# A change to a kernel

A Trainium2 kernel in raw Bass. Each change is traced through the code before it is run; then its result is given, and at the end why.

## The inputs

From the reference program:

~~~python
kernel_name = 'mk_xattn_ffn_d1_seqx_r2_272f84'
~~~

The reference program's inputs, by name, type and shape:

~~~text
x: float32 [2, 1024, 2048]
ctx_4096: float32 [2, 2048, 2048]
L0_xattn_x1_scale: float32 [1]
L0_xattn_x1_zp: float32 [1]
L0_xattn_x2_scale: float32 [1]
L0_xattn_x2_zp: float32 [1]
L0_ffn_W_base: float32 [2048, 2048]
L0_ffn_b_base: float32 [2048]
L0_ffn_W_router: float32 [8, 2048]
L0_ffn_lora_A: float32 [8, 16, 2048]
L0_ffn_lora_B: float32 [8, 2048, 16]
~~~

## The kernel

This version passes the check below. Parts that the changes do not touch are left out, as marked.

~~~python
import concourse.bass as bass
from concourse import mybir
from contextlib import ExitStack
FP32 = mybir.dt.float32
FP16 = mybir.dt.float16
I32 = mybir.dt.int32
U8 = mybir.dt.uint8
ALU = mybir.AluOpType
ACT = mybir.ActivationFunctionType
AX = mybir.AxisListType
P = 128
BATCH = 2
TOKENS = 1024
D = 2048
KT = D // P
JT = D // P
CH = 512
NC = TOKENS // CH
TT = TOKENS // P
E, R = 8, 16
AR = E * R + E
AR1 = AR + 1
EPS = 1e-5
ROUND = 1.5 * 2.0 ** 23
SQRT_D = 46.0
SCALING = 2.0
HALF = KT // 2
PAIRS = KT // 2
STEPS = BATCH * JT
ROWS = BATCH * TT
EXPONENT = 0x7F800000
def xattn_ffn(nc, x, xT, ctx, s1, z1, s2, z2, w_t, w_n, bias, ar, b_t, outT):
    es = ExitStack()
    with es:
        base = (nc.sbuf_base + 31) // 32 * 32
        at = {"top": base}
        def take(name, nbytes):
            at[name] = at["top"]
            at["top"] += (nbytes + 31) // 32 * 32
            return at[name]
        def place(name, shape, dtype, offset):
            return nc.alloc_sbuf_tensor_at(name, shape, dtype, offset=offset)
        def small(name, shape, dtype=FP32):
            n = 1
            for d in shape[1:]:
                n *= d
            return place(name, shape, dtype, take(name, n * (2 if dtype == FP16 else 4)))
        XB = [take(f"xb{b}", JT * 2 * TOKENS * 2) for b in range(BATCH)]
        Q = take("q", KT * TOKENS * 2)
        C = take("c", 2 * KT * P * 4)
        CR = take("cr", 2 * KT * P * 2)
        CU = take("cu", 2 * KT * P)
        ACC = take("acc", TOKENS * 4)
        XT = take("xt", 3 * TOKENS * 4)
        x2p = [place(f"x2p{b}", [P, JT, 2, TOKENS], FP16, XB[b]) for b in range(BATCH)]
        q1T = [place("q1T0", [P, KT, TOKENS], FP16, XB[1]), place("q1T1", [P, KT, TOKENS], FP16, Q)]
        ROW_AT = [XB[0], XB[1] + KT * TOKENS * 2]
        ROW_SLOTS = [4, 2]
        rows = [[place(f"rows{b}_{s}", [P, D], FP32, ROW_AT[b] + s * D * 4) for s in range(ROW_SLOTS[b])] for b in range(BATCH)]
        q1u = [[place(f"q1u{b}_{s}", [P, D], U8, ROW_AT[b] + ROW_SLOTS[b] * D * 4 + s * D) for s in range(2)] for b in range(BATCH)]
        q1w = [[place(f"q1w{b}_{s}", [P, D // 2], FP16, ROW_AT[b] + ROW_SLOTS[b] * D * 4 + s * D) for s in range(2)] for b in range(BATCH)]
        ar_f = place("ar_f", [P, KT, AR], FP32, ROW_AT[1] + 2 * D * 4 + 2 * D)
        ctx_f = [place(f"ctx_f{s}", [P, KT * P], FP32, C + s * KT * P * 4) for s in range(2)]
        ctx_u = [place(f"ctx_u{s}", [P, KT * P], U8, CU + s * KT * P) for s in range(2)]
        ctx_q = [place(f"ctx_q{s}", [P, KT, P], FP16, CR + s * KT * P * 2) for s in range(2)]
        xt = [place(f"xt{s}", [P, TOKENS], FP32, XT + s * TOKENS * 4) for s in range(3)]
        acc = place("acc", [P, TOKENS], FP32, ACC)
        ar_p = [small(f"ar_p{s}", [P, KT, AR1], FP16) for s in range(2)]
# ... lines 69 to 71 left out
        hwT = [place(f"hwT{h}", [P, BATCH * TOKENS], FP16, C + h * BATCH * TOKENS * 2) for h in range(2)]
        shiftB = place("shiftB", [P, BATCH * TOKENS], FP32, C + BATCH * TOKENS * 4)
        rstdB = place("rstdB", [P, BATCH * TOKENS], FP32, CR)
        meanB = place("meanB", [P, BATCH * TOKENS], FP32, CU)
        gt = place("gt", [P, TT, E, E], FP32, XT)
        eq = place("eq", [P, TT, E, E], FP32, XT + CH * 4)
        cent = place("cent", [P, TT, E, R], FP32, XT + 2 * CH * 4)
        u = [place(f"u{s}", [P, CH], FP32, XT + s * CH * 4) for s in range(4)]
        sq = place("sq", [P, CH], FP32, XT + 4 * CH * 4)
        TAIL = XT + 5 * CH * 4
# ... lines 82 to 85 left out
        ones16 = small("ones16", [P, P], FP16)
# ... lines 87 to 92 left out
        par = small("par", [P, 25])
        asum = small("asum", [P, AR])
        nat = small("nat", [P, 2, BATCH * TT])
        nv = small("nv", [P, BATCH, 8, TT])
        natT = small("natT", [3 * TT, BATCH, P])
        bnd = small("bnd", [P, TT])
        red = small("red", [P, 4])
        spread = small("spread", [P, 2 * P])
        colt = small("colt", [P, 2])
        lower = small("lower", [P, E, E])
        logit = small("logit", [P, TT, E])
        rank = small("rank", [P, TT, E])
        ex = small("ex", [P, TT, E])
        tile1 = small("tile1", [P, 2, TT])
        bias_s = small("bias_s", [P, JT])
        wst = small("wst", [P, 2, 8])
        w_max = small("w_max", [P, 2])
        w_exp = small("w_exp", [P, 2, 2])
        wsc = small("wsc", [P, 2, 2, 2])
# ... lines 112 to 115 left out
        def pc(i):
            return par[:, i:i + 1]
        S1, Z1, S2, Z2 = pc(0), pc(1), pc(2), pc(3)
        IS1, IS2, C1, C2, D1, D2 = pc(4), pc(5), pc(6), pc(7), pc(8), pc(9)
        RC1, RC2, LO1, HI1, LO2, HI2 = pc(10), pc(11), pc(12), pc(13), pc(14), pc(15)
        S12, ND1S, ND2S, DDS, YB = pc(16), pc(17), pc(18), pc(19), pc(20)
# ... lines 122 to 125 left out
        pair = [es.enter_context(nc.psum_tensor(f"pair{i}", [P, 2 * CH], FP32)) for i in range(4)]
        bank = [pair[i // 2][:, (i % 2) * CH:(i % 2 + 1) * CH] for i in range(8)]
        scratch = nc.dram_tensor("scratch", [8, P], FP32, kind="Internal").ap()
        nat_rows = nc.dram_tensor("nat_rows", [BATCH, 3, TOKENS], FP32, kind="Internal").ap()
        def sem(name):
            return es.enter_context(nc.semaphore(name))
        par_landed = sem("par_landed")
# ... lines 133 to 142 left out
        q1T_copied = sem("q1T_copied")
# ... lines 144 to 148 left out
        ctx_bytes = sem("ctx_bytes")
        ctx_ready = sem("ctx_ready")
        col_ready = sem("col_ready")
        col_taken = sem("col_taken")
        xt_landed = [sem(f"xt_landed{s}") for s in range(3)]
        xt_ready = sem("xt_ready")
        y_ready = sem("y_ready")
        x2_done = sem("x2_done")
        hi_done = sem("hi_done")
        sq_done = sem("sq_done")
        lo_done = sem("lo_done")
        acc_done = sem("acc_done")
        stat_ready = sem("stat_ready")
        ln_shift = sem("ln_shift")
        ar_landed = sem("ar_landed")
# ... lines 164 to 202 left out
        g_taken = sem("g_taken")
        u_step = sem("u_step")
        u_ready = sem("u_ready")
        stored = [sem(f"stored{s}") for s in range(4)]
        MEAN, VE, STD, RS, RSX, MR, SH, NSM = range(8)
        H_BANKS = [[4, 5, 0], [1, 2, 3]]
        def h_tile(b, t):
            return bank[H_BANKS[b][t // 3]][:, (t % 3) * AR1:(t % 3 + 1) * AR1]
        def nat_bank(b):
            return bank[(7, 5)[b]]
        def h_turned_bank(b, c):
            return bank[(4, 5)[c] if b == 0 else (1, 2)[c]]
        def lora_bank(c):
            return bank[(0, 3)[c % 2]]
        block = es.enter_context(nc.Block())
        @block.sync
        def _(sp):
            def load_rows(T):
                b = T // TT
                s, use = T % ROW_SLOTS[b], (T % TT) // ROW_SLOTS[b]
                if use:
                    sp.wait_ge(q1_bytes, T - ROW_SLOTS[b] + 1)
                sp.dma_start(rows[b][s][:, :], x[T, :, :]).then_inc(rows_landed[b][s], 16)
            def load_ctx(n):
                if n >= 2:
                    sp.wait_ge(ctx_bytes, n - 1)
                sp.dma_start(ctx_f[n % 2][:, :], ctx[n // JT, n % JT, :, :, :].rearrange("p k n -> p (k n)")).then_inc(ctx_landed[n % 2], 16)
            def load_xt(n):
                if n >= 3:
                    sp.wait_ge(sq_done, n - 2)
                    sp.wait_ge(lo_done, n - 2)
                b, j = n // JT, n % JT
                sp.dma_start(xt[n % 3][:, :], xT[j * P:(j + 1) * P, b * TOKENS:(b + 1) * TOKENS]).then_inc(xt_landed[n % 3], 16)
            load_rows(0)
            for i, src in enumerate((s1, z1, s2, z2)):
                sp.dma_start(par[:, i:i + 1], src.rearrange("(a b) -> a b", a=1).to_broadcast([P, 1])).then_inc(par_landed, 16)
            sp.dma_start(bias_s[:, :], bias).then_inc(par_landed, 16)
            for T in range(1, 4):
                load_rows(T)
            load_ctx(0)
            load_rows(4)
            load_ctx(1)
            for T in range(5, TT):
                load_rows(T)
            for n in range(3):
                load_xt(n)
            load_ctx(2)
            load_ctx(3)
            load_rows(TT)
            load_rows(TT + 1)
            sp.dma_start(ar_f[:, :, :], ar).then_inc(ar_landed, 16)
            for n in range(STEPS):
                if n + 4 < STEPS:
                    load_ctx(n + 4)
                if n % 2 and n // 2 + 2 < TT:
                    load_rows(TT + n // 2 + 2)
                if n + 3 < STEPS:
                    load_xt(n + 3)
            def settle():
                sp.wait_ge(par_landed, 16 * 5)
            def load_w(j, before):
                for s in range(2):
                    if before is not None:
                        sp.wait_ge(w_summed, 2 * before - 1 + s)
                    settle()
                    sp.dma_start(w_r[s][:, :], w_n[bass.ds(j * P, P), s * (D // 2):(s + 1) * (D // 2)]).then_inc(wr_landed[s], 16)
                for s in range(2):
                    if before is not None:
                        sp.wait_ge(w_lo, 2 * before - 1 + s)
                    settle()
                    sp.dma_start(w_f[s][:, :, :],
                                 w_t[bass.ds(j, 1), :, s * HALF:(s + 1) * HALF, :].rearrange("a p k o -> (a p) k o")
                                 ).then_inc(wf_landed[s], 16)
            def load_b(j, slot, before):
                if before is not None:
                    sp.wait_ge(b_step, before)
                settle()
                sp.dma_start(b_f[slot][:, :], b_t[:, bass.ds(j * P, P)]).then_inc(b_landed[slot], 16)
            sp.wait_ge(y_ready, STEPS)
            load_w(0, None)
            load_b(0, 0, None)
            load_b(1, 1, None)
            def spread_rows(b):
                sp.wait_ge(nat_copied, b + 1)
                sp.dma_start(nat_rows[b].rearrange("m (t p) -> (m t) p", p=P), natT[:, b, :]).then_inc(nat_out, 16)
                sp.wait_ge(nat_out, 16 * (b + 1))
                for m, dst in enumerate((rstdB, meanB, shiftB)):
                    sp.dma_start(dst[:, b * TOKENS:(b + 1) * TOKENS],
                                 nat_rows[b, m:m + 1, :].to_broadcast([P, TOKENS])).then_inc(spread_landed[b], 16)
# ... lines 292 to 312 left out
            for c in range(4):
                sp.wait_ge(stored[c], 16 * JT)
        @block.scalar
        def _(act):
            A = nc.scalar
            act.wait_ge(par_step, 8)
            def ln_std_of(T):
                act.wait_ge(ln_var, T + 1)
                A.activation(std1[:, T:T + 1], lnt[:, T % 2, 0:1], ACT.Sqrt).then_inc(ln_std, 1)
            def ln_bytes_of(T):
                b = T // TT
                act.wait_ge(ln_scale, T + 1)
                if T % TT >= 2:
                    act.wait_ge(q1_turned, T - 1)
                A.activation(q1u[b][T % 2][:, :].rearrange("p (m k e) -> p m e k", e=2, k=P),
                             rows[b][T % ROW_SLOTS[b]][:, :].rearrange("p (m e k) -> p m e k", e=2, k=P), ACT.Identity,
                             bias=lnt[:, T % 2, 5:6], scale=lnt[:, T % 2, 4:5]).then_inc(q1_bytes, 1)
            def ln_copy(T):
                b, t = T // TT, T % TT
                act.wait_ge(q1_turned, T + 1)
                A.activation(q1T[b][:, :, t * P:(t + 1) * P].rearrange("p (m e) t -> p m e t", e=2),
                             bank[4 + T % 2].bitcast(U8).rearrange("p (m t e) -> p m e t", m=PAIRS, e=2),
                             ACT.Identity, bias=LO1).then_inc(q1T_copied, 1)
            def ctx_bytes_of(n):
                act.wait_ge(ctx_landed[n % 2], 16 * (n // 2 + 1))
                if n >= 2:
                    act.wait_ge(ctx_ready, n - 1)
                A.activation(ctx_u[n % 2][:, :], ctx_f[n % 2][:, :], ACT.Identity, bias=Z2, scale=IS2).then_inc(ctx_bytes, 1)
            def xt_of(n):
                act.wait_ge(col_ready, max(n + 1, 2))
                A.activation(colt[:, n % 2:n % 2 + 1], bank[6][:, n % 2:n % 2 + 1], ACT.Copy, scale=ND1S).then_inc(col_taken, 1)
                act.wait_ge(xt_landed[n % 3], 16 * (n // 3 + 1))
                act.wait_ge(col_taken, n + 1)
                A.activation(xt[n % 3][:, :], xt[n % 3][:, :], ACT.Identity, bias=colt[:, n % 2:n % 2 + 1]).then_inc(xt_ready, 1)
            def hi_of(n):
                b, j = n // JT, n % JT
                act.wait_ge(x2_done, n + 1)
                if j == 0:
                    act.wait_ge(xscale_ready, b + 1)
                A.activation(x2p[b][:, j, 0, :], xt[n % 3][:, :], ACT.Copy, scale=xs[:, b, 0:1]).then_inc(hi_done, 1)
            def sq_of(n):
                A.activation(pair[n % 2][:, :], xt[n % 3][:, :], ACT.Square).then_inc(sq_done, 1)
            ln_std_of(0)
            for T in range(TT):
                if T + 1 < TT:
                    ln_std_of(T + 1)
                ln_bytes_of(T)
                if T >= 1:
                    ln_copy(T - 1)
                if T in (2, 4):
                    ctx_bytes_of(T // 2 - 1)
            ln_copy(TT - 1)
            for n in range(STEPS):
                T = TT + n // 2
                if n == 3:
                    ln_copy(TT)
                if n % 2 == 0 and n >= 4 and T <= ROWS:
                    ln_copy(T - 1)
                xt_of(n)
                if n + 2 < STEPS:
                    ctx_bytes_of(n + 2)
                if n % 2 and T < ROWS:
                    ln_bytes_of(T)
                hi_of(n)
                sq_of(n)
                if n % 2 == 0 and T < ROWS:
                    ln_std_of(T)
                if n == JT + 5:
                    act.wait_ge(ar_scaled, 1)
                    A.activation(ar_p[0][:, :, 0:AR], ar_f[:, :, :], ACT.Copy, scale=asc[:, 0:1]).then_inc(ar_hi, 1)
            def w_sums(j):
                for s in range(2):
                    act.wait_ge(wr_landed[s], 16 * (j + 1))
                    act.wait_ge(w_step, 4 * j + 1 + s)
                    A.activation(w_r[s][:, :], w_r[s][:, :], ACT.Copy, accum_out=wst[:, s, 1:2]).then_inc(w_summed, 1)
# ... lines 388 to 411 left out
        def _(dve):
            V = nc.vector
# ... lines 414 to 428 left out
            def ln_scale_of(T):
                s = T % 2
                dve.wait_ge(ln_std, T + 1)
                V.reciprocal(lnt[:, s, 1:2], std1[:, T:T + 1]).then_inc(ln_newton, 1)
                dve.wait_ge(ln_newton, 3 * T + 1)
                V.tensor_scalar(lnt[:, s, 2:3], lnt[:, s, 1:2], lnt[:, s, 1:2], lnt[:, s, 0:1], ALU.mult, ALU.mult).then_inc(ln_newton, 1)
                dve.wait_ge(ln_newton, 3 * T + 2)
                V.tensor_scalar(lnt[:, s, 3:4], lnt[:, s, 2:3], -0.5, 1.5, ALU.mult, ALU.add).then_inc(ln_newton, 1)
                dve.wait_ge(ln_newton, 3 * T + 3)
                V.scalar_tensor_tensor(lnt[:, s, 4:5], lnt[:, s, 3:4], lnt[:, s, 1:2], IS1, ALU.mult, ALU.mult)
                V.scalar_tensor_tensor(lnt[:, s, 6:7], lnt[:, s, 3:4], lnt[:, s, 1:2], NIS1, ALU.mult, ALU.mult).then_inc(ln_shift, 1)
                dve.wait_ge(ln_shift, T + 1)
                V.scalar_tensor_tensor(lnt[:, s, 5:6], mv[s][:, 0:1], lnt[:, s, 6:7], Z1, ALU.mult, ALU.add).then_inc(ln_scale, 1)
            def bound(b):
                m = mean1[:, b * TT:(b + 1) * TT]
                v = 6 * b
                V.scalar_tensor_tensor(bnd[:, :], m, -1.0, m, ALU.mult, ALU.max).then_inc(bound_step, 1)
                dve.wait_ge(bound_step, v + 1)
                V.scalar_tensor_tensor(bnd[:, :], std1[:, b * TT:(b + 1) * TT], SQRT_D, bnd[:, :], ALU.mult, ALU.add).then_inc(bound_step, 1)
                dve.wait_ge(bound_step, v + 2)
                V.tensor_reduce(red[:, 0:1], bnd[:, :], AX.X, ALU.max).then_inc(bound_step, 1)
                dve.wait_ge(bound_step, v + 3)
                V.tensor_scalar(red[:, 1:2], red[:, 0:1], YB, 1e-30, ALU.add, ALU.max).then_inc(bound_step, 1)
            def xscale(b):
                dve.wait_ge(bound_in, 16 * (b + 1))
                V.tensor_reduce(red[:, 2:3], spread[:, 0:P], AX.X, ALU.max).then_inc(bound_step, 1)
                dve.wait_ge(bound_step, 6 * b + 5)
                V.tensor_scalar(red[:, 2:3].bitcast(I32), red[:, 2:3].bitcast(I32), EXPONENT, None, ALU.bitwise_and).then_inc(bound_step, 1)
                dve.wait_ge(bound_step, 6 * b + 6)
                V.reciprocal(red[:, 3:4], red[:, 2:3])
                V.tensor_scalar(xs[:, b, 1:2], red[:, 2:3], 2.0 ** -14, None, ALU.mult).then_inc(nat_prev, 1)
                dve.wait_ge(nat_prev, b + 1)
                V.tensor_scalar(xs[:, b, 0:1], red[:, 3:4], 2.0 ** 14, None, ALU.mult).then_inc(xscale_ready, 1)
            def ctx_ready_of(n):
                dve.wait_ge(ctx_bytes, n + 1)
                if n >= 2:
                    dve.wait_ge(y_ready, n - 1)
                V.tensor_scalar(ctx_q[n % 2][:, :, :].rearrange("p k n -> p (k n)"), ctx_u[n % 2][:, :], LO2, None, ALU.add).then_inc(ctx_ready, 1)
            def x2_of(n):
                dve.wait_ge(xt_ready, n + 1)
                dve.wait_ge(y_ready, n + 1)
                V.scalar_tensor_tensor(xt[n % 3][:, :], pair[n % 2][:, :], S12, xt[n % 3][:, :], ALU.mult, ALU.add).then_inc(x2_done, 1)
            def lo_of(n):
                b, j = n // JT, n % JT
                dve.wait_ge(hi_done, n + 1)
                V.scalar_tensor_tensor(x2p[b][:, j, 1, :], xt[n % 3][:, :], xs[:, b, 0:1], x2p[b][:, j, 0, :],
                                       ALU.mult, ALU.subtract).then_inc(lo_done, 1)
            def acc_of(n):
                b, j = n // JT, n % JT
                dve.wait_ge(sq_done, n + 1)
                if j == 0:
                    if b:
                        dve.wait_ge(stat_ready, b)
                    V.tensor_copy(acc[:, :], pair[n % 2][:, :]).then_inc(acc_done, 1)
                else:
                    dve.wait_ge(acc_done, n)
                    V.tensor_tensor(acc[:, :], acc[:, :], pair[n % 2][:, :], ALU.add).then_inc(acc_done, 1)
            ln_stats_of(0)
            dve.wait_ge(par_landed, 16 * 5)
            V.memset(ones16[:, :], 1.0)
            V.memset(onesF[:, :], 1.0)
            V.memset(colt[:, :], 0.0)
            V.reciprocal(IS1, S1)
            V.reciprocal(IS2, S2)
            V.tensor_scalar(C1, Z1, ROUND, ROUND, ALU.add, ALU.subtract)
# ... lines 494 to 526 left out
            for T in range(1, TT):
                ln_stats_of(T)
                ln_scale_of(T - 1)
                if T in (3, 5):
                    ctx_ready_of(T // 2 - 1)
            ln_scale_of(TT - 1)
            bound(0)
            def ar_bound():
                V.memset(ar_p[0][:, :, AR:AR1], 1.0)
                V.memset(ar_p[1][:, :, AR:AR1], 0.0)
                dve.wait_ge(ar_landed, 16)
                V.tensor_reduce(red[:, 0:1], ar_f[:, :, :], AX.XY, ALU.max, apply_absolute_value=True).then_inc(ar_max, 1)
                dve.wait_ge(ar_max, 1)
                V.tensor_scalar(red[:, 1:2], red[:, 0:1], 1e-30, None, ALU.max).then_inc(ar_max, 1)
# ... lines 541 to 550 left out
            def ar_low():
                dve.wait_ge(ar_hi, 1)
                V.scalar_tensor_tensor(ar_p[1][:, :, 0:AR], ar_f[:, :, :], asc[:, 0:1],
                                       ar_p[0][:, :, 0:AR], ALU.mult, ALU.subtract).then_inc(ar_lo, 1)
            for n in range(STEPS):
                T = TT + n // 2
                if n % JT == 0:
                    xscale(n // JT)
                x2_of(n)
                if n + 2 < STEPS:
                    ctx_ready_of(n + 2)
                if n % 2 == 0 and T < ROWS:
                    ln_stats_of(T)
                lo_of(n)
                acc_of(n)
                if n % 2 == 0 and T < ROWS:
                    ln_scale_of(T)
                if n == JT - 2:
                    bound(1)
                if n == JT + 1:
                    ar_bound()
                if n == JT + 4:
                    ar_scale()
                if n == JT + 6:
                    ar_low()
            def w_bound_of(j, slot):
                for s in range(2):
                    dve.wait_ge(wr_landed[s], 16 * (j + 1))
                    V.tensor_reduce(wst[:, s, 0:1], w_r[s][:, :], AX.X, ALU.max, apply_absolute_value=True).then_inc(w_step, 1)
                dve.wait_ge(b_landed[slot], 8 * (j + 2 - slot))
                V.tensor_reduce(wst[:, 0, 2:3], b_f[slot][:, :], AX.X, ALU.max, apply_absolute_value=True).then_inc(b_step, 1)
                dve.wait_ge(w_step, 4 * j + 2)
# ... lines 583 to 729 left out
            def out_of(n, j, c, slot, stored_at, first_time):
# ... lines 731 to 740 left out
                dve.wait_ge(u_step, 3 * n + 2)
                V.scalar_tensor_tensor(u[c][:, :], src[:, :, 0, :].rearrange("p a t -> p (a t)"), xs[:, b, 1:2], u[c][:, :], ALU.mult, ALU.add).then_inc(u_step, 1)
                dve.wait_ge(g_ready, n + 1)
                V.tensor_scalar(sq[:, :], lora_bank(c)[:, :], wsc[:, slot, 1, 1:2], hsc[:, b, 1:2], ALU.mult, ALU.mult).then_inc(g_step, 1)
                dve.wait_ge(g_step, 2 * n + 1)
                V.scalar_tensor_tensor(sq[:, :], bank[6 + c % 2][:, :], wsc[:, slot, 1, 0:1], sq[:, :], ALU.mult, ALU.add).then_inc(g_taken, 1)
                dve.wait_ge(g_taken, n + 1)
                V.tensor_tensor(sq[:, :], sq[:, :], rstdB[:, t], ALU.mult).then_inc(g_step, 1)
                dve.wait_ge(g_step, 2 * n + 2)
                dve.wait_ge(u_step, 3 * n + 3)
# ... lines 751 to 772 left out
        def _(pool):
            G = nc.gpsimd
# ... lines 775 to 797 left out
        def _(pe):
            M = nc.tensor
            pe.wait_ge(par_step, 8)
            def turn(T):
                b = T // TT
                pe.wait_ge(q1_bytes, T + 1)
                if T >= 2:
                    pe.wait_ge(q1T_copied, T - 1)
                dst = bank[4 + T % 2].bitcast(FP16)
                for m in range(PAIRS):
                    ins = M.transpose(dst[:, m * P:(m + 1) * P], q1w[b][T % 2][:, m * P:(m + 1) * P], ident16[:, :])
                ins.then_inc(q1_turned, 1)
            def row_sum(T):
                b, t = T // TT, T % TT
                pe.wait_ge(q1T_copied, T + 1)
                for k in range(KT):
                    ins = M.matmul(bank[7][:, T:T + 1], q1T[b][:, k, t * P:(t + 1) * P], ones16[:, 0:1], start=(k == 0), stop=(k == KT - 1))
                return ins
            def columns(n):
                pe.wait_ge(ctx_ready, n + 1)
                if n >= 2:
                    pe.wait_ge(col_taken, n)
                for k in range(KT):
                    ins = M.matmul(bank[6][:, n % 2:n % 2 + 1], ctx_q[n % 2][:, k, :], ones16[:, 0:1], start=(k == 0), stop=(k == KT - 1))
                ins.then_inc(col_ready, 1)
            def chunk(n, c):
                b = n // JT
                if n % JT == 0:
                    pe.wait_ge(q1T_copied, b * TT + (c + 1) * TT // NC)
                if n >= 2:
                    pe.wait_ge(acc_done, n - 1)
                for k in range(KT):
                    ins = M.matmul(bank[2 * (n % 2) + c], ctx_q[n % 2][:, k, :], q1T[b][:, k, c * CH:(c + 1) * CH],
                                   start=(k == 0), stop=(k == KT - 1))
                if c == NC - 1:
                    ins.then_inc(y_ready, 1)
            def stat_sums(b):
                pe.wait_ge(acc_done, (b + 1) * JT)
                for t in range(TT):
                    g = BATCH * TT + b * TT + t
                    ins = M.matmul(bank[7][:, g:g + 1], acc[:, t * P:(t + 1) * P], onesF[:, 0:1], start=True, stop=True)
                ins.then_inc(stat_ready, 1)
            for T in range(TT):
                turn(T)
                if T >= 1:
                    row_sum(T - 1)
                if T in (4, 6):
                    columns(T // 2 - 2)
                    chunk(T // 2 - 2, 0)
            row_sum(TT - 1)
            chunk(0, 1)
            chunk(1, 1)
            for n in range(2, STEPS):
                T = TT + n // 2
                columns(n)
                chunk(n, 0)
                chunk(n, 1)
                if n == JT:
                    stat_sums(0)
                if n == 2:
                    turn(TT)
                if n == 4:
                    row_sum(TT)
                if n % 2 == 0 and n >= 4 and T <= ROWS:
                    row_sum(T - 1)
                if n % 2 and T < ROWS:
                    turn(T)
            def turn_nat(b):
                pe.wait_ge(nat_ready, b + 1)
                M.transpose(nat_bank(b)[0:3 * TT, 0:P], nv[:, b, RSX:SH + 1, :].rearrange("p m t -> p (m t)"), identF[:, :]).then_inc(nat_turned, 1)
            def h_products(b):
                for t in range(TT):
                    if b == 1 and t == TT // 2:
                        turn_nat(0)
                    if b == 0 and t == 6:
                        pe.wait_ge(acc_done, STEPS)
                    for q, (xh, ah) in enumerate(((0, 0), (1, 0), (0, 1))):
                        for k in range(KT):
                            ins = M.matmul(h_tile(b, t), x2p[b][:, k, xh, t * P:(t + 1) * P], ar_p[ah][:, k, :],
                                           start=(k == 0 and q == 0), stop=(k == KT - 1 and q == 2))
                    ins.then_inc(h_ready, 1)
# ... lines 879 to 887 left out
            def turn_h(b):
                pe.wait_ge(hw_ready, b + 1)
                if b == 0:
                    pe.wait_ge(nat_copied, 1)
                for c in range(NC):
                    for q in range(4):
                        ins = M.transpose(h_turned_bank(b, c)[:, q * P:(q + 1) * P], cent[:, 4 * c + q, :, :].rearrange("p e r -> p (e r)"), identF[:, :])
                    ins.then_inc(h_turned, 1)
            turn_h(0)
            def base_tile(j, slot, first_time):
                pe.wait_ge(w_lo, 2 * j + 2)
                pe.wait_ge(b_step, 4 * j + 4)
                for c in range(4):
# ... lines 901 to 903 left out
                            turn_h(b)
                    if first_time and c == 1:
                        turn_nat(1)
                    dst = bank[6 + c % 2][:, :]
                    if not (first_time and c < 2):
                        pe.wait_ge(g_taken, 4 * j + c - 1)
                    for k in range(KT):
                        for q, (wh, xh) in enumerate(((0, 0), (0, 1), (1, 0))):
# ... lines 912 to 924 left out
def kernel(**inputs):
# ... lines 926 to 931 left out
    W = g["L0_ffn_W_base"]
# ... lines 933 to 946 left out
    for name, a in arrays.items():
        a = np.ascontiguousarray(a)
        feeds[f"in_{name}"] = a
        args.append(nc.dram_tensor(f"in_{name}", a.shape, mb.dt.from_np(a.dtype), kind="ExternalInput").ap())
    args.append(nc.dram_tensor("outT", (D, BATCH * TOKENS), mb.dt.float32, kind="ExternalOutput").ap())
# ... lines 952 to 956 left out
~~~

## The check

Each version is built for the chip and then run in the instruction-level simulator with its race detector on. The run must end, and the outputs must be finite and agree with the reference within bounds. A version can fail by a data race, a semaphore race, a deadlock, NaN or inf, wrong values, a read of memory that it has not written, or a refusal by the build. The simulator fills memory that was never written with NaN and refuses most reads of bytes that still belong to an earlier tile.

## Change 1, to the kernel above

~~~diff
--- before.py
+++ after.py
@@ -16,6 +16,13 @@
 JT = D // P
 CH = 512
 NC = TOKENS // CH
+W3 = 342
+NCH = 3
+QW = NCH * W3
+WIDTH = [W3, W3, TOKENS - 2 * W3]
+NEED = [3, 6, 8]
+RING = 4
+NQ = 3
 TT = TOKENS // P
 E, R = 8, 16
 AR = E * R + E
@@ -27,6 +34,9 @@
 HALF = KT // 2
 PAIRS = KT // 2
 STEPS = BATCH * JT
+GROUPS = [[0, 1, 2]] + [[n] for n in range(3, JT)] + [[JT, JT + 1]] + [[n] for n in range(JT + 2, STEPS)]
+ORDER = [(n, c) for g in GROUPS for c in range(NCH) for n in g]
+POS = {nc_: i for i, nc_ in enumerate(ORDER)}
 ROWS = BATCH * TT
 EXPONENT = 0x7F800000
 def xattn_ffn(nc, x, xT, ctx, s1, z1, s2, z2, w_t, w_n, bias, ar, b_t, outT):
@@ -46,23 +56,23 @@
                 n *= d
             return place(name, shape, dtype, take(name, n * (2 if dtype == FP16 else 4)))
         XB = [take(f"xb{b}", JT * 2 * TOKENS * 2) for b in range(BATCH)]
-        Q = take("q", KT * TOKENS * 2)
+        Q = take("q", KT * QW * 2)
         C = take("c", 2 * KT * P * 4)
-        CR = take("cr", 2 * KT * P * 2)
-        CU = take("cu", 2 * KT * P)
+        CR = take("cr", NQ * KT * P * 2)
+        CU = take("cu", KT * P)
         ACC = take("acc", TOKENS * 4)
         XT = take("xt", 3 * TOKENS * 4)
         x2p = [place(f"x2p{b}", [P, JT, 2, TOKENS], FP16, XB[b]) for b in range(BATCH)]
-        q1T = [place("q1T0", [P, KT, TOKENS], FP16, XB[1]), place("q1T1", [P, KT, TOKENS], FP16, Q)]
-        ROW_AT = [XB[0], XB[1] + KT * TOKENS * 2]
-        ROW_SLOTS = [4, 2]
+        q1T = [place("q1T0", [P, KT, QW], FP16, XB[1]), place("q1T1", [P, KT, QW], FP16, Q)]
+        ROW_AT = [XB[0], XB[1] + KT * QW * 2]
+        ROW_SLOTS = [7, 2]
         rows = [[place(f"rows{b}_{s}", [P, D], FP32, ROW_AT[b] + s * D * 4) for s in range(ROW_SLOTS[b])] for b in range(BATCH)]
         q1u = [[place(f"q1u{b}_{s}", [P, D], U8, ROW_AT[b] + ROW_SLOTS[b] * D * 4 + s * D) for s in range(2)] for b in range(BATCH)]
         q1w = [[place(f"q1w{b}_{s}", [P, D // 2], FP16, ROW_AT[b] + ROW_SLOTS[b] * D * 4 + s * D) for s in range(2)] for b in range(BATCH)]
         ar_f = place("ar_f", [P, KT, AR], FP32, ROW_AT[1] + 2 * D * 4 + 2 * D)
         ctx_f = [place(f"ctx_f{s}", [P, KT * P], FP32, C + s * KT * P * 4) for s in range(2)]
-        ctx_u = [place(f"ctx_u{s}", [P, KT * P], U8, CU + s * KT * P) for s in range(2)]
-        ctx_q = [place(f"ctx_q{s}", [P, KT, P], FP16, CR + s * KT * P * 2) for s in range(2)]
+        ctx_u = place("ctx_u", [P, KT * P], U8, CU)
+        ctx_q = [place(f"ctx_q{s}", [P, KT, P], FP16, CR + s * KT * P * 2) for s in range(NQ)]
         xt = [place(f"xt{s}", [P, TOKENS], FP32, XT + s * TOKENS * 4) for s in range(3)]
         acc = place("acc", [P, TOKENS], FP32, ACC)
         ar_p = [small(f"ar_p{s}", [P, KT, AR1], FP16) for s in range(2)]
@@ -72,7 +82,7 @@
         hwT = [place(f"hwT{h}", [P, BATCH * TOKENS], FP16, C + h * BATCH * TOKENS * 2) for h in range(2)]
         shiftB = place("shiftB", [P, BATCH * TOKENS], FP32, C + BATCH * TOKENS * 4)
         rstdB = place("rstdB", [P, BATCH * TOKENS], FP32, CR)
-        meanB = place("meanB", [P, BATCH * TOKENS], FP32, CU)
+        meanB = place("meanB", [P, BATCH * TOKENS], FP32, CR + BATCH * TOKENS * 4)
         gt = place("gt", [P, TT, E, E], FP32, XT)
         eq = place("eq", [P, TT, E, E], FP32, XT + CH * 4)
         cent = place("cent", [P, TT, E, R], FP32, XT + 2 * CH * 4)
@@ -94,15 +104,16 @@
         asum = small("asum", [P, AR])
         nat = small("nat", [P, 2, BATCH * TT])
         nv = small("nv", [P, BATCH, 8, TT])
-        natT = small("natT", [3 * TT, BATCH, P])
+        LATE = CR + 2 * BATCH * TOKENS * 4
+        natT = place("natT", [3 * TT, BATCH, P], FP32, LATE)
         bnd = small("bnd", [P, TT])
         red = small("red", [P, 4])
         spread = small("spread", [P, 2 * P])
         colt = small("colt", [P, 2])
         lower = small("lower", [P, E, E])
-        logit = small("logit", [P, TT, E])
-        rank = small("rank", [P, TT, E])
-        ex = small("ex", [P, TT, E])
+        logit = place("logit", [P, TT, E], FP32, LATE + BATCH * P * 4)
+        rank = place("rank", [P, TT, E], FP32, LATE + BATCH * P * 4 + TT * E * 4)
+        ex = place("ex", [P, TT, E], FP32, LATE + BATCH * P * 4 + 2 * TT * E * 4)
         tile1 = small("tile1", [P, 2, TT])
         bias_s = small("bias_s", [P, JT])
         wst = small("wst", [P, 2, 8])
@@ -149,11 +160,10 @@
         ctx_bytes = sem("ctx_bytes")
         ctx_ready = sem("ctx_ready")
         col_ready = sem("col_ready")
-        col_taken = sem("col_taken")
+        col_added = sem("col_added")
         xt_landed = [sem(f"xt_landed{s}") for s in range(3)]
-        xt_ready = sem("xt_ready")
         y_ready = sem("y_ready")
-        x2_done = sem("x2_done")
+        y_taken = sem("y_taken")
         hi_done = sem("hi_done")
         sq_done = sem("sq_done")
         lo_done = sem("lo_done")
@@ -205,15 +215,17 @@
         u_ready = sem("u_ready")
         stored = [sem(f"stored{s}") for s in range(4)]
         MEAN, VE, STD, RS, RSX, MR, SH, NSM = range(8)
-        H_BANKS = [[4, 5, 0], [1, 2, 3]]
+        H_BANKS = [[6, 0, 1], [2, 3, 4]]
         def h_tile(b, t):
             return bank[H_BANKS[b][t // 3]][:, (t % 3) * AR1:(t % 3 + 1) * AR1]
         def nat_bank(b):
-            return bank[(7, 5)[b]]
+            return bank[(7, 0)[b]]
         def h_turned_bank(b, c):
-            return bank[(4, 5)[c] if b == 0 else (1, 2)[c]]
+            return bank[(6, 0)[c] if b == 0 else (2, 3)[c]]
+        def base_bank(c):
+            return bank[(5, 7)[c % 2]]
         def lora_bank(c):
-            return bank[(0, 3)[c % 2]]
+            return bank[(1, 4)[c % 2]]
         block = es.enter_context(nc.Block())
         @block.sync
         def _(sp):
@@ -234,30 +246,31 @@
                 b, j = n // JT, n % JT
                 sp.dma_start(xt[n % 3][:, :], xT[j * P:(j + 1) * P, b * TOKENS:(b + 1) * TOKENS]).then_inc(xt_landed[n % 3], 16)
             load_rows(0)
-            for i, src in enumerate((s1, z1, s2, z2)):
-                sp.dma_start(par[:, i:i + 1], src.rearrange("(a b) -> a b", a=1).to_broadcast([P, 1])).then_inc(par_landed, 16)
-            sp.dma_start(bias_s[:, :], bias).then_inc(par_landed, 16)
-            for T in range(1, 4):
-                load_rows(T)
+            load_rows(1)
+            load_rows(2)
             load_ctx(0)
+            load_rows(3)
+            load_ctx(1)
             load_rows(4)
-            load_ctx(1)
-            for T in range(5, TT):
-                load_rows(T)
-            for n in range(3):
+            load_rows(5)
+            load_rows(6)
+            load_xt(0)
+            load_rows(7)
+            load_xt(1)
+            load_xt(2)
+            load_ctx(2)
+            load_rows(TT)
+            load_ctx(3)
+            load_rows(TT + 1)
+            load_ctx(4)
+            load_ctx(5)
+            sp.dma_start(ar_f[:, :, :], ar).then_inc(ar_landed, 16)
+            for n in range(3, STEPS):
                 load_xt(n)
-            load_ctx(2)
-            load_ctx(3)
-            load_rows(TT)
-            load_rows(TT + 1)
-            sp.dma_start(ar_f[:, :, :], ar).then_inc(ar_landed, 16)
-            for n in range(STEPS):
-                if n + 4 < STEPS:
-                    load_ctx(n + 4)
-                if n % 2 and n // 2 + 2 < TT:
-                    load_rows(TT + n // 2 + 2)
                 if n + 3 < STEPS:
-                    load_xt(n + 3)
+                    load_ctx(n + 3)
+                if n % 2 and (n + 1) // 2 < TT:
+                    load_rows(TT + (n + 1) // 2)
             def settle():
                 sp.wait_ge(par_landed, 16 * 5)
             def load_w(j, before):
@@ -278,8 +291,10 @@
                     sp.wait_ge(b_step, before)
                 settle()
                 sp.dma_start(b_f[slot][:, :], b_t[:, bass.ds(j * P, P)]).then_inc(b_landed[slot], 16)
-            sp.wait_ge(y_ready, STEPS)
+            sp.wait_ge(y_ready, len(ORDER))
             load_w(0, None)
+            sp.wait_ge(sq_done, STEPS - 2)
+            sp.wait_ge(lo_done, STEPS - 2)
             load_b(0, 0, None)
             load_b(1, 1, None)
             def spread_rows(b):
@@ -315,6 +330,9 @@
         @block.scalar
         def _(act):
             A = nc.scalar
+            for i, src in enumerate((s1, z1, s2, z2)):
+                act.dma_start(par[:, i:i + 1], src.rearrange("(a b) -> a b", a=1).to_broadcast([P, 1])).then_inc(par_landed, 16)
+            act.dma_start(bias_s[:, :], bias).then_inc(par_landed, 16)
             act.wait_ge(par_step, 8)
             def ln_std_of(T):
                 act.wait_ge(ln_var, T + 1)
@@ -331,27 +349,27 @@
                 b, t = T // TT, T % TT
                 act.wait_ge(q1_turned, T + 1)
                 A.activation(q1T[b][:, :, t * P:(t + 1) * P].rearrange("p (m e) t -> p m e t", e=2),
-                             bank[4 + T % 2].bitcast(U8).rearrange("p (m t e) -> p m e t", m=PAIRS, e=2),
+                             bank[6].bitcast(U8).rearrange("p (m t e) -> p m e t", m=PAIRS, e=2),
                              ACT.Identity, bias=LO1).then_inc(q1T_copied, 1)
             def ctx_bytes_of(n):
                 act.wait_ge(ctx_landed[n % 2], 16 * (n // 2 + 1))
-                if n >= 2:
-                    act.wait_ge(ctx_ready, n - 1)
-                A.activation(ctx_u[n % 2][:, :], ctx_f[n % 2][:, :], ACT.Identity, bias=Z2, scale=IS2).then_inc(ctx_bytes, 1)
-            def xt_of(n):
-                act.wait_ge(col_ready, max(n + 1, 2))
-                A.activation(colt[:, n % 2:n % 2 + 1], bank[6][:, n % 2:n % 2 + 1], ACT.Copy, scale=ND1S).then_inc(col_taken, 1)
-                act.wait_ge(xt_landed[n % 3], 16 * (n // 3 + 1))
-                act.wait_ge(col_taken, n + 1)
-                A.activation(xt[n % 3][:, :], xt[n % 3][:, :], ACT.Identity, bias=colt[:, n % 2:n % 2 + 1]).then_inc(xt_ready, 1)
+                if n >= 1:
+                    act.wait_ge(ctx_ready, n)
+                A.activation(ctx_u[:, :], ctx_f[n % 2][:, :], ACT.Identity, bias=Z2, scale=IS2).then_inc(ctx_bytes, 1)
+            def col_add_of(n):
+                act.wait_ge(col_ready, n + 1)
+                act.wait_ge(y_taken, POS[n, NCH - 1] + 1)
+                A.activation(xt[n % 3][:, :], xt[n % 3][:, :], ACT.Identity, bias=colt[:, n % 2:n % 2 + 1]).then_inc(col_added, 1)
             def hi_of(n):
                 b, j = n // JT, n % JT
-                act.wait_ge(x2_done, n + 1)
+                act.wait_ge(col_added, n + 1)
                 if j == 0:
                     act.wait_ge(xscale_ready, b + 1)
                 A.activation(x2p[b][:, j, 0, :], xt[n % 3][:, :], ACT.Copy, scale=xs[:, b, 0:1]).then_inc(hi_done, 1)
             def sq_of(n):
-                A.activation(pair[n % 2][:, :], xt[n % 3][:, :], ACT.Square).then_inc(sq_done, 1)
+                if n >= 1:
+                    act.wait_ge(acc_done, n)
+                A.activation(pair[2][:, :], xt[n % 3][:, :], ACT.Square).then_inc(sq_done, 1)
             ln_std_of(0)
             for T in range(TT):
                 if T + 1 < TT:
@@ -359,25 +377,24 @@
                 ln_bytes_of(T)
                 if T >= 1:
                     ln_copy(T - 1)
-                if T in (2, 4):
-                    ctx_bytes_of(T // 2 - 1)
+                if T in (2, 3, 5):
+                    ctx_bytes_of((0, 0, 0, 1, 1, 2)[T])
             ln_copy(TT - 1)
+            ctx_bytes_of(3)
             for n in range(STEPS):
                 T = TT + n // 2
-                if n == 3:
-                    ln_copy(TT)
-                if n % 2 == 0 and n >= 4 and T <= ROWS:
-                    ln_copy(T - 1)
-                xt_of(n)
-                if n + 2 < STEPS:
-                    ctx_bytes_of(n + 2)
-                if n % 2 and T < ROWS:
-                    ln_bytes_of(T)
+                if n % 2 == 0 and T < ROWS:
+                    ln_std_of(T)
+                col_add_of(n)
                 hi_of(n)
                 sq_of(n)
+                if n + 4 < STEPS:
+                    ctx_bytes_of(n + 4)
                 if n % 2 == 0 and T < ROWS:
-                    ln_std_of(T)
-                if n == JT + 5:
+                    ln_bytes_of(T)
+                if n % 2 and T < ROWS:
+                    ln_copy(T)
+                if n == JT + 7:
                     act.wait_ge(ar_scaled, 1)
                     A.activation(ar_p[0][:, :, 0:AR], ar_f[:, :, :], ACT.Copy, scale=asc[:, 0:1]).then_inc(ar_hi, 1)
             def w_sums(j):
@@ -461,13 +478,22 @@
                 V.tensor_scalar(xs[:, b, 0:1], red[:, 3:4], 2.0 ** 14, None, ALU.mult).then_inc(xscale_ready, 1)
             def ctx_ready_of(n):
                 dve.wait_ge(ctx_bytes, n + 1)
-                if n >= 2:
-                    dve.wait_ge(y_ready, n - 1)
-                V.tensor_scalar(ctx_q[n % 2][:, :, :].rearrange("p k n -> p (k n)"), ctx_u[n % 2][:, :], LO2, None, ALU.add).then_inc(ctx_ready, 1)
-            def x2_of(n):
-                dve.wait_ge(xt_ready, n + 1)
-                dve.wait_ge(y_ready, n + 1)
-                V.scalar_tensor_tensor(xt[n % 3][:, :], pair[n % 2][:, :], S12, xt[n % 3][:, :], ALU.mult, ALU.add).then_inc(x2_done, 1)
+                if n >= NQ:
+                    dve.wait_ge(y_ready, POS[n - NQ, NCH - 1] + 1)
+                V.tensor_scalar(ctx_q[n % NQ][:, :, :].rearrange("p k n -> p (k n)"), ctx_u[:, :], LO2, None, ALU.add).then_inc(ctx_ready, 1)
+            def take_y(n, c):
+                at = POS[n, c]
+                dve.wait_ge(y_ready, at + 1)
+                if c == 0:
+                    dve.wait_ge(xt_landed[n % 3], 16 * (n // 3 + 1))
+                else:
+                    dve.wait_ge(y_taken, POS[n, c - 1] + 1)
+                if c == NCH - 1:
+                    if n >= 2:
+                        dve.wait_ge(col_added, n - 1)
+                    V.tensor_scalar(colt[:, n % 2:n % 2 + 1], bank[at % RING][:, WIDTH[c]:WIDTH[c] + 1], ND1S, None, ALU.mult).then_inc(col_ready, 1)
+                t = slice(c * W3, c * W3 + WIDTH[c])
+                V.scalar_tensor_tensor(xt[n % 3][:, t], bank[at % RING][:, 0:WIDTH[c]], S12, xt[n % 3][:, t], ALU.mult, ALU.add).then_inc(y_taken, 1)
             def lo_of(n):
                 b, j = n // JT, n % JT
                 dve.wait_ge(hi_done, n + 1)
@@ -479,15 +505,16 @@
                 if j == 0:
                     if b:
                         dve.wait_ge(stat_ready, b)
-                    V.tensor_copy(acc[:, :], pair[n % 2][:, :]).then_inc(acc_done, 1)
+                    V.tensor_copy(acc[:, :], pair[2][:, :]).then_inc(acc_done, 1)
                 else:
                     dve.wait_ge(acc_done, n)
-                    V.tensor_tensor(acc[:, :], acc[:, :], pair[n % 2][:, :], ALU.add).then_inc(acc_done, 1)
+                    V.tensor_tensor(acc[:, :], acc[:, :], pair[2][:, :], ALU.add).then_inc(acc_done, 1)
             ln_stats_of(0)
             dve.wait_ge(par_landed, 16 * 5)
             V.memset(ones16[:, :], 1.0)
             V.memset(onesF[:, :], 1.0)
-            V.memset(colt[:, :], 0.0)
+            for b in range(BATCH):
+                V.memset(q1T[b][:, :, TOKENS:QW], 1.0)
             V.reciprocal(IS1, S1)
             V.reciprocal(IS2, S2)
             V.tensor_scalar(C1, Z1, ROUND, ROUND, ALU.add, ALU.subtract)
@@ -527,8 +554,12 @@
             for T in range(1, TT):
                 ln_stats_of(T)
                 ln_scale_of(T - 1)
-                if T in (3, 5):
-                    ctx_ready_of(T // 2 - 1)
+                if T in (3, 4):
+                    ctx_ready_of(T - 3)
+                if T == 6:
+                    take_y(0, 0)
+                if T == 7:
+                    ctx_ready_of(2)
             ln_scale_of(TT - 1)
             bound(0)
             def ar_bound():
@@ -552,27 +583,62 @@
                 dve.wait_ge(ar_hi, 1)
                 V.scalar_tensor_tensor(ar_p[1][:, :, 0:AR], ar_f[:, :, :], asc[:, 0:1],
                                        ar_p[0][:, :, 0:AR], ALU.mult, ALU.subtract).then_inc(ar_lo, 1)
-            for n in range(STEPS):
+            take_y(1, 0)
+            take_y(2, 0)
+            take_y(0, 1)
+            take_y(1, 1)
+            xscale(0)
+            ln_stats_of(TT)
+            take_y(2, 1)
+            take_y(0, 2)
+            ctx_ready_of(3)
+            ln_scale_of(TT)
+            take_y(1, 2)
+            ctx_ready_of(4)
+            lo_of(0)
+            take_y(2, 2)
+            ln_stats_of(TT + 1)
+            acc_of(0)
+            lo_of(1)
+            acc_of(1)
+            for n in range(3, STEPS):
                 T = TT + n // 2
-                if n % JT == 0:
-                    xscale(n // JT)
-                x2_of(n)
+                if n == JT + 1:
+                    take_y(n, 1)
+                    xscale(1)
+                    take_y(n - 1, 2)
+                    ctx_ready_of(n + 2)
+                    take_y(n, 2)
+                    lo_of(n - 1)
+                    acc_of(n - 1)
+                    continue
                 if n + 2 < STEPS:
                     ctx_ready_of(n + 2)
+                take_y(n, 0)
+                if n % 2 and T < ROWS:
+                    ln_scale_of(T)
+                lo_of(n - 1)
+                if n == JT:
+                    take_y(n + 1, 0)
+                else:
+                    take_y(n, 1)
+                acc_of(n - 1)
                 if n % 2 == 0 and T < ROWS:
                     ln_stats_of(T)
-                lo_of(n)
-                acc_of(n)
-                if n % 2 == 0 and T < ROWS:
-                    ln_scale_of(T)
-                if n == JT - 2:
+                if n == JT - 1:
                     bound(1)
-                if n == JT + 1:
+                if n == JT:
+                    take_y(n, 1)
+                else:
+                    take_y(n, 2)
+                if n == JT + 4:
                     ar_bound()
-                if n == JT + 4:
+                if n == JT + 6:
                     ar_scale()
-                if n == JT + 6:
+                if n == JT + 8:
                     ar_low()
+            lo_of(STEPS - 1)
+            acc_of(STEPS - 1)
             def w_bound_of(j, slot):
                 for s in range(2):
                     dve.wait_ge(wr_landed[s], 16 * (j + 1))
@@ -743,7 +809,7 @@
                 dve.wait_ge(g_ready, n + 1)
                 V.tensor_scalar(sq[:, :], lora_bank(c)[:, :], wsc[:, slot, 1, 1:2], hsc[:, b, 1:2], ALU.mult, ALU.mult).then_inc(g_step, 1)
                 dve.wait_ge(g_step, 2 * n + 1)
-                V.scalar_tensor_tensor(sq[:, :], bank[6 + c % 2][:, :], wsc[:, slot, 1, 0:1], sq[:, :], ALU.mult, ALU.add).then_inc(g_taken, 1)
+                V.scalar_tensor_tensor(sq[:, :], base_bank(c)[:, :], wsc[:, slot, 1, 0:1], sq[:, :], ALU.mult, ALU.add).then_inc(g_taken, 1)
                 dve.wait_ge(g_taken, n + 1)
                 V.tensor_tensor(sq[:, :], sq[:, :], rstdB[:, t], ALU.mult).then_inc(g_step, 1)
                 dve.wait_ge(g_step, 2 * n + 2)
@@ -801,9 +867,9 @@
             def turn(T):
                 b = T // TT
                 pe.wait_ge(q1_bytes, T + 1)
-                if T >= 2:
-                    pe.wait_ge(q1T_copied, T - 1)
-                dst = bank[4 + T % 2].bitcast(FP16)
+                if T >= 1:
+                    pe.wait_ge(q1T_copied, T)
+                dst = bank[6].bitcast(FP16)
                 for m in range(PAIRS):
                     ins = M.transpose(dst[:, m * P:(m + 1) * P], q1w[b][T % 2][:, m * P:(m + 1) * P], ident16[:, :])
                 ins.then_inc(q1_turned, 1)
@@ -813,24 +879,17 @@
                 for k in range(KT):
                     ins = M.matmul(bank[7][:, T:T + 1], q1T[b][:, k, t * P:(t + 1) * P], ones16[:, 0:1], start=(k == 0), stop=(k == KT - 1))
                 return ins
-            def columns(n):
-                pe.wait_ge(ctx_ready, n + 1)
-                if n >= 2:
-                    pe.wait_ge(col_taken, n)
+            def chunk(n, c):
+                b, at = n // JT, POS[n, c]
+                if c == 0:
+                    pe.wait_ge(ctx_ready, n + 1)
+                pe.wait_ge(q1T_copied, b * TT + NEED[c])
+                if at >= RING:
+                    pe.wait_ge(y_taken, at - RING + 1)
                 for k in range(KT):
-                    ins = M.matmul(bank[6][:, n % 2:n % 2 + 1], ctx_q[n % 2][:, k, :], ones16[:, 0:1], start=(k == 0), stop=(k == KT - 1))
-                ins.then_inc(col_ready, 1)
-            def chunk(n, c):
-                b = n // JT
-                if n % JT == 0:
-                    pe.wait_ge(q1T_copied, b * TT + (c + 1) * TT // NC)
-                if n >= 2:
-                    pe.wait_ge(acc_done, n - 1)
-                for k in range(KT):
-                    ins = M.matmul(bank[2 * (n % 2) + c], ctx_q[n % 2][:, k, :], q1T[b][:, k, c * CH:(c + 1) * CH],
+                    ins = M.matmul(bank[at % RING][:, 0:W3], ctx_q[n % NQ][:, k, :], q1T[b][:, k, c * W3:(c + 1) * W3],
                                    start=(k == 0), stop=(k == KT - 1))
-                if c == NC - 1:
-                    ins.then_inc(y_ready, 1)
+                ins.then_inc(y_ready, 1)
             def stat_sums(b):
                 pe.wait_ge(acc_done, (b + 1) * JT)
                 for t in range(TT):
@@ -841,27 +900,39 @@
                 turn(T)
                 if T >= 1:
                     row_sum(T - 1)
-                if T in (4, 6):
-                    columns(T // 2 - 2)
-                    chunk(T // 2 - 2, 0)
+                if T in (3, 4, 6):
+                    chunk((3, 4, 6).index(T), 0)
+                if T == 6:
+                    chunk(0, 1)
+            chunk(1, 1)
             row_sum(TT - 1)
-            chunk(0, 1)
-            chunk(1, 1)
-            for n in range(2, STEPS):
-                T = TT + n // 2
-                columns(n)
+            chunk(2, 1)
+            for n in range(3):
+                chunk(n, 2)
+            for n in range(3, STEPS):
+                m = (n - 2) // 2
+                if n == JT:
+                    chunk(n, 0)
+                    chunk(n + 1, 0)
+                    turn(TT + m)
+                    chunk(n, 1)
+                    continue
+                if n == JT + 1:
+                    chunk(n, 1)
+                    stat_sums(0)
+                    chunk(n - 1, 2)
+                    chunk(n, 2)
+                    row_sum(TT + m)
+                    continue
                 chunk(n, 0)
+                if n == 3:
+                    turn(TT)
                 chunk(n, 1)
-                if n == JT:
-                    stat_sums(0)
-                if n == 2:
-                    turn(TT)
-                if n == 4:
-                    row_sum(TT)
-                if n % 2 == 0 and n >= 4 and T <= ROWS:
-                    row_sum(T - 1)
-                if n % 2 and T < ROWS:
-                    turn(T)
+                if n % 2 == 0 and m < TT:
+                    turn(TT + m)
+                if n % 2 and m < TT:
+                    row_sum(TT + m)
+                chunk(n, 2)
             def turn_nat(b):
                 pe.wait_ge(nat_ready, b + 1)
                 M.transpose(nat_bank(b)[0:3 * TT, 0:P], nv[:, b, RSX:SH + 1, :].rearrange("p m t -> p (m t)"), identF[:, :]).then_inc(nat_turned, 1)
@@ -869,8 +940,9 @@
                 for t in range(TT):
                     if b == 1 and t == TT // 2:
                         turn_nat(0)
-                    if b == 0 and t == 6:
-                        pe.wait_ge(acc_done, STEPS)
+                    if b == 0 and t == 3:
+                        pe.wait_ge(y_taken, len(ORDER))
+                        pe.wait_ge(col_ready, STEPS)
                     for q, (xh, ah) in enumerate(((0, 0), (1, 0), (0, 1))):
                         for k in range(KT):
                             ins = M.matmul(h_tile(b, t), x2p[b][:, k, xh, t * P:(t + 1) * P], ar_p[ah][:, k, :],
@@ -904,7 +976,7 @@
                             turn_h(b)
                     if first_time and c == 1:
                         turn_nat(1)
-                    dst = bank[6 + c % 2][:, :]
+                    dst = base_bank(c)[:, :]
                     if not (first_time and c < 2):
                         pe.wait_ge(g_taken, 4 * j + c - 1)
                     for k in range(KT):
~~~

### Trace

1. The diff in order.
- Constants: W3=342, NCH=3, QW=1026, WIDTH=[342,342,340], NEED=[3,6,8], RING=4, NQ=3; GROUPS, ORDER and POS number 96 chunks.
- SBUF: q grows to KT*QW*2, CR to three slots, CU shrinks to one; q1T gets two extra columns; row slots 7 and 2; meanB, natT, logit, rank, ex move to offsets counted from CR.
- Semaphores: col_taken, xt_ready, x2_done go; col_added and y_taken come.
- Banks: ring 0-3, square in pair[2] (banks 4, 5), turn in bank 6, row sums and statistics in 7; tail banks re-mapped.
- SP: load order; par DMAs move to ACT. ACT: col_add_of after y_taken. DVE: take_y. PE: chunk without columns.

2. Space. XB[b] is 16*2*1024*2 = 65536 bytes. Region 0: 7 rows * 8192 = 57344, plus q1u 2*2048 = 4096, total 61440, which fits. Region 1: q1T0 16*1026*2 = 32832, rows 16384, q1u 4096, ar_f 16*136*4 = 8704: total 62016, which fits. Growth: q +64, CR +4096, CU -2048; natT (1024) and three 256-byte tiles leave the small area, -1792. Net is +320 bytes. The absolute total cannot be formed, since lines are left out.

3. CR is 12288 bytes, but the names placed from its start on take more. Is NQ*KT*P*2 = 3*16*128*2 = 12288? Yes. CU follows at CR+12288 with 2048, so CU ends at CR+14336; ACC follows, 4096, ending at CR+18432. meanB therefore covers CR+8192 to CR+16384, through CU and half of ACC. LATE = CR+16384, and natT takes 1024, then 768: end CR+18176, inside ACC. Old meanB at CU covered CU 4096 + ACC 4096, so use of ACC late is the existing pattern.

4. Is acc dead before those late writes? acc is last read by stat_sums(1). natT is written after turn_nat, which needs nat_ready, derived from statistics of that batch. For turn_nat(0), placed in h_products(1) at t=4, PE order puts it after h_products(0), which waits `pe.wait_ge(acc_done, STEPS)` in the old form; the new one waits y_taken and col_ready only. natT holds both batches, so a copy for batch 0 into natT would land in ACC while acc is still live only if stat_sums(1) is not done. stat_sums(1) is called in the omitted PE lines 879 to 887, or nearby. The order of nat copying is in `natural` and neighbouring lines, left out; if stat_sums(1) precedes h_products(1), PE completes matmuls in program order per the Trainium skill's TensorE page, so turn_nat(0) follows it. The printed lines do not show that it fails.

5. spread_rows(0) writes rstdB at CR, meanB and shiftB after nat_copied. shiftB is in C (ctx_f), unchanged. ctx_q readers finished: SP waited `y_ready, len(ORDER)` = 96. meanB's lower half now overlaps ctx_q[2] and CU, whose reader ctx_ready_of(31) precedes chunk 31. Batch 0 of meanB is CR+8192 to +12288 = ctx_q[2]; batch 1 is CR+12288 to +16384 = CU and the first half of ACC. This second write follows nat_copied 2, hence the statistics of batch 1. logit, rank and ex in ACC's second part are written by `route`, left out; that needs h, after h_products. Does acc's end order with it? DVE itself does acc_of(31) before; the matmul reader stat_sums(1) is in the unseen PE lines. The softmax h scaling also needs statistics, by name. Not shown to break.

6. Ones columns. `V.memset(q1T[b][:, :, TOKENS:QW], 1.0)` writes columns 1024, 1025. For b=0, this lies in XB[1], for b=1 in q. chunk c=2 reads 684:1026, 342 wide; column WIDTH[2]=340 of the result is ctx summed against ones. x2p[1] overwrites q1T0 later: hi_of(16) writes x2p[1][j=0] at XB[1]+0..4096. Last reader of q1T0 is chunk(15,2), and y_taken of (16,2) lies later on PE, so hi_of(16) is ordered. ROW_AT[1] = XB[1]+32832 starts after q1T0; rows1_0 spans 32832 to 41216..., read by ln_bytes. x2p[1][j] at j*4096: j=8 starts at 32768, n=24. Row use for batch 1 ends by n=15ish. ar_f at 32832+16384+4096=53312 to 62016; j=13 covers 53248..57344, n=29. ar_low at n=JT+8=24 before lo_of(29) on DVE; hi_of(29) on ACT waits col_added(29), which waits y_taken at n=29 on DVE, issued after ar_low. Does take_y's completion imply ar_low's read completed? DVE is strict FIFO with completion in order. ACT's own read of ar_f is at n=23. Closed.

7. x2p[0] overwrites rows0: hi_of(0) writes XB[0], last reads by ln_bytes of T=7 on ACT, covered by `q1_bytes` 8, turn(7) on PE and the `q1_turned` 8 wait in ACT's ln_copy(7); ln_stats DVE reads earlier, waited through. The PE's q1w reads at XB[0]+57344: j=14, far later. lo_of(0) on DVE follows hi_done. Fine. Row slots 7: T=7 uses slot 0 with `q1_bytes >= 1`; DVE's statistics of T=0 precede ln_scale. Good.

8. load_rows for batch 1: n odd 3..., (n+1)//2 = 2..7 for n=3..13; all six rows issued. Slot 0 use 1 at T=10 waits q1_bytes>=9, i.e. ln_bytes_of(8) on ACT at n=0. Before it SP: load_xt(3) waits sq_done 1, lo_done 1; load_ctx(6) waits ctx_bytes 5, issued at ACT n=0. Consistent. rows1 slots at XB[1]+32832: first loaded unguarded, nothing earlier there.

9. PE trace, first trips. chunk(0,0) after turn(3): needs q1T_copied 3, ctx_ready 1. turn(4) needs copied 4. chunk(0..2,0) at 0,1,2; chunk(0,1) is at 3, after turn(6), with copied 6. chunk(1,1) at 4 needs y_taken 1: DVE take_y(0,0) at T=6. chunk(2,0) at T=6 needs ctx_ready 3: DVE issues ctx_ready_of(2) at T=7, after ln_stats_of(7), ln_scale_of(6) (needs ln_std 7). ACT ctx_bytes_of(2) at T=5 needs ctx_ready 2: DVE at T=4. ACT T=6, ln_bytes_of(6) needs q1_turned 5: turn(4) done. ACT ln_bytes_of(7) needs turned 6. ln_std_of(7) sits at ACT T=6, before ln_copy(5); DVE T=7 needs ln_std 7 (T=6), issued at ACT T=5. Good. take_y(0,0) waits xt_landed, SP's load_xt(0) after row 6, no wait. load_ctx(2) waits ctx_bytes 1; fine.

10. Middle of DVE. Y consumption order equals ORDER: (0,0),(1,0),(2,0),(0,1),(1,1),(2,1),(0,2),(1,2),(2,2), matching. xscale(0) waits bound_in, from GPSIMD/other roundtrip, which needs bound(0). Is PE or ACT stalled by it? Only until bound_in lands: bound(0) stands earlier on DVE, so there is no cycle. ACT ctx_bytes_of(3) needs ctx_ready 3 and ctx_landed: load_ctx(3) waits ctx_bytes 2. Good. load_ctx(4) waits ctx_bytes 3, load_ctx(5) ctx_bytes 4.

11. ACT n=0: ln_std_of(8) needs ln_stats_of(8), DVE before take_y(2,1). DVE ln_scale_of(8) needs ln_std 9. col_add_of(0) needs y_taken 7, col_ready 1. hi, sq(0). ctx_bytes_of(4) needs ctx_ready 4 and ctx_landed. ln_bytes_of(8) needs ln_scale. DVE ctx_ready_of(4) waits ctx_bytes 5: ACT reaches it after sq(0); it also waits y_ready POS[1,2]+1=8. Fine. lo_of(0) wants hi_done. Then ACT n=1: col_add(1) needs y_taken 8, already. sq_of(1) needs acc_done 1: DVE take_y(2,2), ln_stats_of(9), acc_of(0). ln_stats_of(9) waits rows landed, unguarded. ctx_bytes_of(5) needs ctx_ready 5, done. ln_copy(8) at ACT n=1 needs q1_turned 9: turn(8) on PE is at n=3 between chunk(3,0) and chunk(3,1). chunk(3,0), POS 9, needs ctx_ready 4 and y_taken 6. DVE acc_of(1) needs sq(1), before ln_copy. Good.

12. ACT n=2: ln_std_of(9), col_add(2), sq(2) needs acc_done 2, ctx_bytes_of(6) needs ctx_ready 6: DVE n=3 first statement ctx_ready_of(5), needing y_ready POS[2,2]+1=9 and ctx_bytes 6 (ACT n=1, before ln_copy(8)). Then take_y(3,0) needs xt_landed for xt slot 0, SP: sq_done 1, lo_done 1. ln_scale_of(9) needs ln_std 10 at ACT n=2; ACT n=1's ln_copy(8) needs turn(8), available. lo_of(2), take_y(3,1), acc_of(2), take_y(3,2), where col_added 2 is satisfied. ACT ln_bytes_of(9) needs ln_scale. ACT n=3: col_add(3), ..., ln_copy(9) needs turn(9), PE n=4, m=1. chunk(4,0) needs ctx_ready 5. row_sum(8) at n=3 or 5? For n=3, m=0, odd: row_sum(8), needing copied 9: ACT n=1. n=4 turn(9). n=5 m=1 row_sum(9). Consistent; turn(10) at n=6 needs q1_bytes 11: ACT n=4, ln_bytes_of(10). Steady.

13. Last row tile of batch 1: turn(8+7) at m=7 for n=16, the special branch; row_sum at n=17. Turn(15) needs q1_bytes 16 at ACT n=14, fine. ACT ln_copy(15) at n=15. PE n=16 chunk(16,0),(17,0) need q1T_copied 8+3; chunk(16,1) needs 14; chunk(17,1) 14; chunk(16,2) 16. chunk(17,0) needs ctx_ready 18: DVE at n=15 does ctx_ready_of(17), waits y_ready POS[14,2]+1. Good. DVE n=16: ctx_ready_of(18) first, waits y_ready POS[15,2]+1 and ctx_bytes 19, at ACT n=14: available.

14. ORDER for group [16,17]: (16,0),(17,0),(16,1),(17,1),(16,2),(17,2), positions 48..53. DVE n=16: take_y(16,0), lo(15), take_y(17,0), acc(15), take_y(16,1). xt slot of 17 is 2, previous user 14: freed by sq 15, lo_of(14) at DVE n=15; fine. n=17: take_y(17,1), xscale(1), take_y(16,2), ctx_ready_of(19), take_y(17,2), lo/acc(16). chunk(16,2) comes after stat_sums(0), which waits acc_done 16: acc(15) at DVE n=16, after take_y(17,0) but sq(15) needs only take_y(15,2). Closed. acc_of(16) waits stat_ready 1; available. ACT col_add(16) needs POS 52+1; ctx_ready_of(19) waits ctx_bytes 20 at ACT n=15, where ln_copy(15) follows it. Good.

15. n=18: DVE `lo_of(17)`, `acc_of(17)`; none of lo/acc skipped, as n=17 handles 16. ln_scale_of for odd n gives T=8+n//2: n=3→9, …, 15→15; ln_stats even n=4→10..14→15. Complete. bound(1) at n=15 is after ln_scale(15).

16. Rings: bank at%4 reuse requires y_taken at-3. colt read precedes STT on the same engine; y_taken's completion covers both reads through in-order finish. Bank 4-5 square versus turn bank 6 and row_sum bank 7: nothing shares. A start in bank 7's row_sum is in unchanged form, each column complete.

17. Is the bank access bounded? 342 fp32 = 1368 bytes < 2048. The view [P,1] colt is fp32. take_y's DVE reads one PSUM operand each. POS-based col_add wait: colt is written with col_ready; ACT waits col_ready n+1. Is colt rewrite guarded by col_added n-1? Yes.

18. Could a semaphore race arise? y_taken is only DVE, y_ready only PE, col_ready only DVE, col_added only ACT. par_landed DMAs all wait for 80, from one queue. load_b moved waits sq_done 30 and lo_done 30; b_f lies in unseen TAIL lines. load_w runs before those waits; w_r's and w_f's places are in lines 82 to 85 or 69 to 71, left out. Formerly y_ready==STEPS implied acc_done 30, hence sq and lo done to 29. Now y_ready 96 implies y_taken 92, thus take_y(30,1): position 91 is (30,1), after lo_of(29) on DVE and acc(28) only. The author's added waits are for b_f, which suggests only b_f is in XT.

19. Tail banks. h_tile b=0: banks 6, 0, 1; t=0..2 on bank 6, whose last reader ln_copy(15) is ordered through q1T_copied in chunk(16,2). At t=3 `y_taken 96` frees 0-3. b=1 uses banks 2, 3, 4: bank 4 is the square's; t=6 of b=1. Is pair[2] read done by acc_of(31)? The old wait acc_done STEPS is removed. ar_p readiness and stat_sums(1) (wait acc_done 32) likely sit in lines 879-887, and x2p[1] low for j=15 needs lo_done. turn_nat(0) at t=4 needs nat_ready. Column 7 of statistics batch 1 must come somewhere; stat_sums(1) before or after h_products(1) is unseen. base bank 5 comes later. lora bank 4 is later than h readout.

20. Weighing. Every printed wait chain through the 96 chunks closes, spaces fit, and each moved buffer is ordered by named waits except where lines are left out. The riskiest new access is h_products(1) writing bank 4 without the old acc_done wait; `pe.wait_ge(acc_done, (b + 1) * JT)` in stat_sums(1) closes it if that call stands earlier, which is not printed. A pass is forecast, with a race as the remaining risk.

Verdict before the run: it passes the check (chance of passing: 75 in 100).

### Result

The version passed the check. It also gave the right result on a Trainium2 chip.

## Why change 1 passed

A near version failed with a data race:

~~~text
RaceCondition: Single-core race (core 0)
WRITE(b_f0_104) without proper synchronization with prior op READ(xt2_79) which is Activation instruction #176, but this WRITE is only synchronized with Activation instructions through #175. The current op is SDMA packets on HWDGE queue of SP (qSPDynamicHW) engines 0,1,2,3,4,5,6,7,8,9,10,11,12,13,14,15 (#85 on engine 0).
Prior Instruction I-1032 : ACT Activation wait:S[acc_done]>=29 out=[dt.float32@pair2_set:[[1024, 128], [1, 1024]]] in=[dt.float32@xt2_79_set:[[1024, 128], [1, 1024]], 0, 1, 0] func=ActivationFunctionType.Square  update:S[sq_done]++1
[cut]
~~~

From that version to this one:

~~~diff
--- before.py
+++ after.py
@@ -294,4 +294,6 @@
             sp.wait_ge(y_ready, len(ORDER))
             load_w(0, None)
+            sp.wait_ge(sq_done, STEPS - 2)
+            sp.wait_ge(lo_done, STEPS - 2)
             load_b(0, 0, None)
             load_b(1, 1, None)
~~~

The fragile place is SP's early `load_b(0, 0, None)`. It writes `b_f0`, which overlaps `xt2`, as the message shows. The last step on that slot is n = 29 (29 % 3 = 2), so `sq_of(29)` and `lo_of(29)` must have read it first.

SP's `y_ready` wait at 96 does not order this. The last chunk, position 95, waits for `y_taken` 92, whose last increment is `take_y(30, 1)` at position 91. On DVE that stands after `lo_of(29)` but before `acc_of(29)`, the instruction that waits for `sq_done` 30. Only work up to `hi_of(29)` on ACT is implied.

The near version's message says this: the Square reading `xt2_79` waits for `acc_done` 29, so it is `sq_of(29)`, Activation #176, and the write is ordered only through #175, likely `hi_of(29)`.

`sp.wait_ge(sq_done, STEPS - 2)` waits for 30 and covers that read; the `lo_done` wait covers `lo_of(29)`. In the earlier kernel chunk 31 waited for `acc_done` 30, which carried `sq_done` 30 into `y_ready`. The rule, that a DMA's reuse of bytes that another engine reads needs a wait covering their last reader, comes from the message; the counts come from the code. This version also gave the right result on a chip.

The trace in hindsight. The forecast was right. Step 18 decided it: position 91 is `take_y(30, 1)`, after `lo_of(29)` and "acc(28) only". It did not name `xt2` or show why 30 suffices, and step 20 chose bank 4 as the riskiest access.

Step 5, "lower half now overlaps ctx_q[2] and CU": the lower half is CR+8192 to CR+12288, `ctx_q[2]` alone. Step 6, "rows1_0 spans 32832 to 41216": it ends at 41024. Step 6 also gives `hi_of(16)` the bytes 0 to 4096 and puts `y_taken` on PE: `hi_of` writes only plane 0, the first 2048 bytes, and `y_taken` is raised by DVE, after PE's chunk (16, 2). Step 14, "sq(15) needs only take_y(15,2)": `sq_of(15)` also waits for `acc_done` 15, which `acc_of(14)` raises at n = 15, so the chain still closes. Step 19, "Column 7 of statistics batch 1": these sums go to bank 7, columns 24 to 31.

Steps 4, 5, 19 and 20 rested on left-out PE lines; step 18's "suggests only b_f is in XT" was a guess. The pass settles that the checker found no race there.

To carry over. When a per-step wait on the consumers becomes a finer ring wait, recount which reader the final semaphore value still implies before a later DMA reuses an input slot's bytes. Here it covered `lo_of(29)` but not `sq_of(29)`.
